# A change to a kernel

A Trainium2 kernel in Tile. Each change is traced through the code before it is run; then its result is given, and at the end why.

## The inputs

The reference program's inputs, by name, type and shape:

~~~text
L0_attn_x: float32 [8, 512, 512]
L0_attn_lora_start_indices: int32 [4]
L0_attn_Wq: float32 [512, 512]
L0_attn_Aq: float32 [4, 16, 512]
L0_attn_Bq: float32 [4, 512, 16]
L0_attn_Wk: float32 [512, 512]
L0_attn_Ak: float32 [4, 16, 512]
L0_attn_Bk: float32 [4, 512, 16]
L0_attn_Wv: float32 [512, 512]
L0_attn_Av: float32 [4, 16, 512]
L0_attn_Bv: float32 [4, 512, 16]
L0_attn_Wo: float32 [512, 512]
L0_attn_Ao: float32 [4, 16, 512]
L0_attn_Bo: float32 [4, 512, 16]
L0_ffn_ln1_w: float32 [512]
L0_ffn_ln2_w: float32 [512]
L0_ffn_Wq: float32 [512, 512]
L0_ffn_Wk: float32 [512, 512]
L0_ffn_Wv: float32 [512, 512]
L0_ffn_Wo: float32 [512, 512]
L0_ffn_A: float32 [512, 16]
L0_ffn_B: float32 [16, 2048]
L0_ffn_W_in_base: float32 [2048, 512]
L0_ffn_W_up_base: float32 [2048, 512]
L0_ffn_W_down: float32 [512, 2048]
~~~

## The kernel

This version passes the check below.

~~~python
from contextlib import ExitStack
import numpy as np
import concourse.bass as bass
import concourse.tile as tile
from concourse import mybir
from concourse.masks import make_identity
F32 = mybir.dt.float32
FPR = mybir.dt.float32r
F16 = mybir.dt.float16
BF = mybir.dt.bfloat16
I32 = mybir.dt.int32
AF = mybir.ActivationFunctionType
ALU = mybir.AluOpType
AX = mybir.AxisListType
ENG = mybir.EngineType
S, D, H, HD, FF, R, NA = 512, 512, 16, 32, 2048, 16, 4
SCALE = 1.0 / float(np.sqrt(np.float32(HD)))
PSHIFT = 10.0 * float(np.log(2.0)) * float(np.sqrt(HD)) / 2.0**14
NEG = -1.0e30
MUNIT = 2.0**14
PREP, DELAY = 2.0, 12.0
WE, MIDX, SLOT = 2.0, 3, 2
WX, WY, WO, WP, WL = 0.3, 1.1, 0.5, 1.0, 2.0
def attn_factory(tc, a, out, NB):
    nc = tc.nc
    V, A, P, T = nc.vector, nc.scalar, nc.gpsimd, nc.tensor
    def f(x):
        return x.bitcast(F32)
    def r(x):
        return x.bitcast(FPR)
    sb = tc.alloc_tile_pool(name="sb", bufs=1)
    ps = tc.alloc_tile_pool(name="ps", bufs=1, space=bass.MemoryType.PSUM)
    dr = tc.alloc_tile_pool(name="dr", bufs=1, space=bass.MemoryType.DRAM)
    cnt = [0]
    def nm(t):
        cnt[0] += 1
        return f"{t}_{cnt[0]}"
    def st(shape, dt, tag, bufs=1):
        return sb.tile(shape, dt, tag=tag, name=nm(tag), bufs=bufs)
    spare = {"on": True, "n": 0}
    def pt(shape, tag="s", bufs=4):
        if tag == "s" and spare["on"]:
            spare["n"] += 1
            tag, bufs = (("s", 4), ("acc0", 1), ("s", 4), ("acc1", 1), ("s", 4), ("gu", 1), ("s", 4))[spare["n"] % 7]
        return ps.tile(shape, F32, tag=tag, name=nm("p" + tag), bufs=bufs)
    def dt_(shape, dt, tag, bufs=1):
        return dr.tile(shape, dt, tag=tag, name=nm("d" + tag), bufs=bufs)
    load = nc.sync.dma_start
    state = {"pe": None}
    def PE(ins):
        state["pe"] = ins.ins
        return ins
    ident = st([128, 128], F32, "ident")
    make_identity(nc, ident)
    identb = st([128, 128], BF, "identb")
    V.tensor_copy(identb, ident)
    mq = st([128, 128], BF, "mq")
    P.memset(mq, 0.0)
    P.affine_select(out=mq, in_=mq, compare_op=ALU.is_ge, fill=NEG, base=0,
                    pattern=[[-1, 128]], channel_multiplier=1)
    mk = st([128, 128], BF, "mk")
    P.memset(mk, 0.0)
    P.affine_select(out=mk, in_=mk, compare_op=ALU.is_ge, fill=NEG, base=0,
                    pattern=[[1, 128]], channel_multiplier=-1)
    ones = st([128, 128], F32, "ones")
    V.memset(ones, 1.0)
    onesb = st([128, 128], BF, "onesb")
    V.memset(onesb, 1.0)
    identh = st([128, 128], F16, "identh")
    V.tensor_copy(identh, ident)
    nb = st([128, 18], F32, "nb")
    load(out=nb, in_=a["nb"])
    cos = st([128, 512], F32, "cos")
    load(out=cos, in_=a["cos"])
    sin = st([128, 512], F32, "sin")
    load(out=sin, in_=a["sin"])
    ln1 = st([128, 4], F32, "ln1")
    load(out=ln1, in_=a["ln1"])
    ln2 = st([128, 4], F32, "ln2")
    load(out=ln2, in_=a["ln2"])
    sc = st([128, 16], F32, "sc")
    NS = 4
    qst = [st([98, 2, 512], F16, f"qst{i}") for i in range(NS)]
    kst = [st([98, 2, 512], F16, f"kst{i}") for i in range(NS)]
    for i in range(NS):
        P.memset(kst[i][96:98], MUNIT)
    bmx = [st([128, 2, 4, 4], F32, f"bmx{i}") for i in range(2)]
    for i in range(2):
        P.memset(bmx[i], -3.0e38)
    vv = st([128, 4, 16, 66], F16, "vv")
    P.memset(vv[:, :, :, 32:33], 1.0)
    def small(shape=(128, 1), dt=F32, tag="sm"):
        n = int(np.prod(shape[1:]))
        return st(list(shape), dt, f"{tag}{n}", 6)
    def rsqrt(x, n):
        i = small((128, n), I32)
        V.tensor_single_scalar(i, x.bitcast(I32), 1, op=ALU.logical_shift_right)
        y = small((128, n), I32)
        V.tensor_scalar(y, i, -1.0, 1597463007.0, ALU.mult, ALU.add)
        y = y.bitcast(F32)
        for _ in range(3):
            t = small((128, n))
            V.scalar_tensor_tensor(t, y, -0.5, y, ALU.mult, ALU.mult)
            t2 = small((128, n))
            V.tensor_tensor(t2, t, x, ALU.mult)
            y2 = small((128, n))
            V.scalar_tensor_tensor(y2, t2, 1.5, y, ALU.add, ALU.mult)
            y = y2
        return y
    def pow2(x, dst, inv):
        V.tensor_single_scalar(dst.bitcast(I32), x.bitcast(I32), 0x7F800000, op=ALU.bitwise_and)
        V.tensor_scalar(inv.bitcast(I32), dst.bitcast(I32), -1.0, 2130706432.0, ALU.mult, ALU.add)
    def psum_all(cols, n):
        p = pt([128, 512])
        T.matmul(p[:, :n], ones, cols, start=True, stop=True)
        o = small((128, 1))
        V.tensor_reduce(o, p[:, :n], AX.X, ALU.add)
        return o
    def pmax_all(col):
        p = pt([128, 512])
        T.transpose(p[0:1, 0:128], col, ident)
        m = small((128, 1))
        V.tensor_reduce(m[0:1], p[0:1, 0:128], AX.X, ALU.max)
        p2 = pt([128, 512])
        T.matmul(p2[:, 0:1], ones[0:1, :], m[0:1], start=True, stop=True)
        o = small((128, 1))
        V.tensor_copy(o, p2[:, 0:1])
        return o
    def sqmax(x):
        t = small((128, 4))
        V.tensor_tensor(t, x, x, ALU.mult)
        m = small((128, 1))
        V.tensor_reduce(m, t, AX.X, ALU.max)
        return pmax_all(m)
    def rownorms(raw, lnw, m):
        p = pt([128, 512])
        for k in range(4):
            q = st([128, 512], BF, "sqb", 2)[:, 0:256]
            A.activation(q, raw[:, k], AF.Square, scale=1.0 if lnw is None else lnw[:, k : k + 1])
            T.matmul(p[:, 0:256], onesb, q, start=k == 0, stop=k == 3)
        V.tensor_reduce(m, p[:, 0:256], AX.X, ALU.max)
    def mm3(p, wh, wl, xh, xl, first, last):
        T.matmul(p, wh, xh, start=first, stop=False)
        T.matmul(p, wh, xl, start=False, stop=False)
        PE(T.matmul(p, wl, xh, start=False, stop=last))
    s_w1 = dt_([4, 2, 128, 2, 4, 256], F32, "w1")
    s_w2 = dt_([3, 2, 128, 2, 4, 256], F16, "w2")
    s_iu = dt_([16, 128, 2, 2, 4, 128], F16, "iu")
    s_wd = dt_([16, 128, 2, 512], F32, "wd")
    s_la = dt_([NA * 128, 512], F32, "la")
    s_lb = dt_([513, 512], F32, "lb")
    s_xn = [dt_([4, 128, 512], F32, f"xn{i}") for i in range(2)]
    sti = small((128, 4), I32)
    load(out=sti, in_=a["starts"])
    stf = small((128, 4))
    V.tensor_copy(stf, sti)
    bi = st([128, 8, 4], I32, "bi")
    P.iota(bi, pattern=[[1, 8], [0, 4]], base=0, channel_multiplier=0)
    bf = st([128, 8, 4], F32, "bf")
    V.tensor_copy(bf, bi)
    cmp_ = st([128, 8, 4], F32, "cmp")
    V.tensor_tensor(cmp_, bf, stf.unsqueeze(1).to_broadcast([128, 8, 4]), ALU.is_ge)
    cn = st([128, 8], F32, "cn")
    V.tensor_reduce(cn, cmp_, AX.X, ALU.add)
    V.tensor_scalar(cn, cn, -1.0, 0.0, ALU.add, ALU.max)
    V.tensor_scalar(cn, cn, float(NA - 1), None, ALU.min)
    pi = small((128, 1), I32)
    P.iota(pi, pattern=[[0, 1]], base=0, channel_multiplier=1)
    pf = small((128, 1))
    V.tensor_copy(pf, pi)
    ia = st([128, 8], F32, "ia")
    V.tensor_scalar(ia, cn, 128.0, pf, ALU.mult, ALU.add)
    idxa = st([128, 8], I32, "idxa")
    V.tensor_copy(idxa, ia)
    ib = st([128, 5, 8], F32, "ib")
    for j in range(5):
        V.tensor_scalar(ib[:, j], cn, nb[:, 13 + j : 14 + j], nb[:, 8 + j : 9 + j], ALU.mult, ALU.add)
    idxb = st([128, 5, 8], I32, "idxb")
    V.tensor_copy(idxb, ib)
    def gather(dst, src, col):
        P.indirect_dma_start(out=dst, out_offset=None, in_=src, in_offset=bass.IndirectOffsetOnAxis(ap=col, axis=0))
    vsq = st([128, 8], F32, "vsq")
    brow = st([128, 1], F32, "brow")
    V.memset(vsq, 0.0)
    def raw_w1(i, g, tag="iu"):
        raw = st([128, 4, 256], F32, tag, 2)
        load(out=raw, in_=a["w1"][i, g])
        return raw
    def prep_w1(i, g, raw):
        if i == 2:
            w = [st([128, 4, 256], F32, "hl", 4) for _ in range(2)]
        else:
            t = st([128, 2, 4, 256], F32, "xT" if i < 2 and g == 1 else "w", 2)
            w = [t[:, 0], t[:, 1]]
        A.copy(r(w[0]), raw)
        V.tensor_tensor(r(w[1]), raw, w[0], ALU.subtract)
        if i == 2:
            junk = st([128, 1024], BF, "t", 4)
            A.activation(junk, raw.rearrange("p k c -> p (k c)"), AF.Square,
                         accum_out=vsq[:, g : g + 1])
        return w
    def keep_w1(i, g, w):
        for z in range(2):
            load(out=s_w1[i, g][:, z], in_=w[z])
    def lora_raw():
        raw = st([128, 1024], F32, "hl", 4)
        load(out=raw, in_=a["la"])
        rb = [st([128, 512], F32, "y", 4) for _ in range(2)]
        for j in range(2):
            load(out=rb[j], in_=a["lb"][:, j])
        return raw, rb
    def prep_lora(raw, rb):
        hi = st([128, 1024], F32, "hl", 4)
        A.copy(r(hi), raw)
        lo = st([128, 1024], F32, "hl", 4)
        V.tensor_tensor(r(lo), raw, hi, ALU.subtract)
        dst = s_la.rearrange("(x p) c -> p x c", x=NA)
        for z, t in ((0, hi), (1, lo)):
            load(out=dst[:, :, 256 * z : 256 * z + 256], in_=t.rearrange("p (x c) -> p x c", x=NA))
        zt = st([128, 512], F32, "t", 4)
        V.memset(zt[0:1], 0.0)
        load(out=s_lb[512:513], in_=zt[0:1])
        for j in range(2):
            hb = st([128, 512], F32, "hq", 4)
            A.copy(r(hb), rb[j])
            lb = st([128, 512], F32, "hq", 4)
            V.tensor_tensor(r(lb), rb[j], hb, ALU.subtract)
            for h in range(2):
                for z, t in ((0, hb), (1, lb)):
                    q = (2 * j + h) * 128 + z * 64
                    load(out=s_lb[q : q + 64], in_=t[64 * h : 64 * h + 64])
    def lora_norms(raw, rb):
        q = st([128, 512], BF, "sqb", 2)
        A.activation(q, rb[0], AF.Square)
        bm = small((128, 8))
        for j in range(2):
            p = pt([128, 512])
            rows = slice(64 * j, 64 * j + 64)
            T.matmul(p, onesb[rows], q[rows], start=True, stop=True)
            V.tensor_reduce(bm[:, j : j + 1], p, AX.X, ALU.max)
        V.tensor_tensor(brow, bm[:, 0:1], bm[:, 1:2], ALU.max)
        rv = raw.rearrange("p (x c) -> p x c", c=64)
        for c0, n, col in ((32, 16, 2), (0, 32, 4)):
            junk = st([128, 1024], BF, "t", 4)
            A.activation(junk[:, 0 : 16 * n].rearrange("p (x c) -> p x c", x=16), rv[:, :, c0 : c0 + n], AF.Square,
                         accum_out=vsq[:, col : col + 1])
        junk = st([128, 1024], BF, "t", 4)
        A.activation(junk[0:64, 0:512], rb[1][0:64], AF.Square, accum_out=vsq[0:64, 3:4])
    vb2 = st([128, 1], F32, "vb2")
    qb2 = st([128, 1], F32, "qb2")
    def exps(ex, s, inv):
        V.tensor_scalar(ex[:, 0:1], inv, inv, SCALE, ALU.mult, ALU.mult)
        V.tensor_scalar(ex[:, 1:2], s, s, PSHIFT, ALU.mult, ALU.mult)
    def query_bound(m):
        w2 = small()
        V.tensor_reduce(w2, m, AX.X, ALU.max)
        ab = small()
        a2 = psum_all(vsq[:, 4:5], 1)
        V.tensor_tensor(ab, a2, brow[:, 0:1], ALU.mult)
        V.tensor_tensor(qb2, ab, w2, ALU.add)
        V.tensor_scalar(qb2, qb2, 4.2, 1e-30, ALU.mult, ALU.max)
    def value_bound():
        wv2 = psum_all(vsq[:, 0:2], 2)
        av2 = psum_all(vsq[:, 2:3], 1)
        bv2 = psum_all(vsq[:, 3:4], 1)
        ab2 = small()
        V.tensor_tensor(ab2, av2, bv2, ALU.mult)
        V.tensor_tensor(vb2, ab2, wv2, ALU.add)
        V.tensor_scalar(vb2, vb2, 2.0, 1e-30, ALU.mult, ALU.max)
    wa = st([128, 2, 4, 112], FPR, "wa")
    ah = st([128, 2, 4, 112], F16, "ah")
    bst = st([112, 1024], FPR, "bst")
    nsq = st([128, 32], F32, "nsq")
    p2 = st([128, 1], F32, "p2")
    i2 = st([128, 1], F32, "i2")
    kept = []
    def keep():
        while kept:
            keep_w1(*kept.pop(0))
            yield PREP
    def prep2():
        k = 0
        for i in range(3):
            for g in range(2):
                raw = st([128, 4, 256], F32, "wd", 2)
                load(out=raw, in_=a["w2"][i, g])
                rownorms(raw, ln1, nsq[:, k : k + 1])
                k += 1
                yield PREP
        b2 = small()
        V.tensor_reduce(b2, nsq[:, 0:6], AX.X, ALU.max)
        V.tensor_scalar(b2, b2, 1.05, 1e-30, ALU.mult, ALU.max)
        pow2(rsqrt(b2, 1), p2, i2)
        V.tensor_scalar(sc[:, 0:4], ln1, p2, 2.0**14, ALU.mult, ALU.mult)
        V.tensor_scalar(sc[:, 5:6], i2, 2.0**-10, None, ALU.mult)
        s7 = small()
        V.tensor_scalar(s7, p2, 2.0**7, None, ALU.mult)
        i7 = small()
        V.tensor_scalar(i7, i2, 2.0**-7, None, ALU.mult)
        exps(sc[:, 12:14], s7, i7)
        for i in range(3):
            for g in range(2):
                raw = st([128, 4, 256], F32, "wd", 2)
                load(out=raw, in_=a["w2"][i, g])
                for kk in range(4):
                    P.tensor_scalar(raw[:, kk], raw[:, kk], sc[:, kk : kk + 1], 1.0, ALU.mult, ALU.mult)
                w = st([128, 2, 4, 256], F16, "iu", 2)
                A.copy(w[:, 0], raw)
                V.tensor_tensor(w[:, 1], raw, w[:, 0], ALU.subtract)
                load(out=s_w2[i, g], in_=w)
                yield PREP
        a112 = st([128, 4, 112], F32, "t", 4)
        load(out=a112, in_=a["a112"])
        wps = pt([128, 4, 128])
        for kk in range(4):
            raw = st([128, 4, 256], F32, "hl", 4)
            rw = raw[:, 0:2].rearrange("p a b -> p (a b)")
            load(out=rw, in_=a["wo2"][:, kk])
            for c in range(4):
                T.matmul(wps[:, c, 0:112], rw[:, c * 128 : c * 128 + 128], a112[:, kk],
                         start=(kk == 0 and c == 0), stop=(kk == 3 and c == 3), skip_group_check=True)
        A.copy(wa[:, 0], wps[:, :, 0:112])
        V.tensor_tensor(wa[:, 1], wps[:, :, 0:112], f(wa[:, 0]), ALU.subtract)
        yield PREP
    def prep3():
        l2m = sqmax(ln2)
        a112 = st([128, 4, 112], F32, "t", 4)
        load(out=a112, in_=a["a112"])
        k = 0
        for q in range(16):
            raw = st([128, 4, 256], F32, "hl", 4)
            rf = raw.rearrange("p a b -> p (a b)")
            load(out=rf, in_=a["wiu"][q])
            junk = st([128, 1024], BF, "t", 4)
            A.activation(junk, rf, AF.Square, accum_out=nsq[:, k : k + 1])
            k += 1
            yield PREP
        junk = st([128, 1024], BF, "t", 4)
        A.activation(junk[:, 0:448], a112.rearrange("p a b -> p (a b)"), AF.Square, accum_out=nsq[:, k : k + 1])
        f2 = psum_all(nsq[:, 0:17], 17)
        b2 = small()
        V.tensor_scalar(b2, f2, l2m, 1e-30, ALU.mult, ALU.max)
        pow2(rsqrt(b2, 1), p2, i2)
        V.tensor_scalar(sc[:, 6:10], ln2, p2, 2.0**14, ALU.mult, ALU.mult)
        V.tensor_scalar(sc[:, 10:11], i2, 2.0**-25, None, ALU.mult)
        V.tensor_scalar(sc[:, 11:12], i2, i2, 2.0**-49, ALU.mult, ALU.mult)
        for kk in range(4):
            P.tensor_scalar(a112[:, kk], a112[:, kk], sc[:, 6 + kk : 7 + kk], 1.0, ALU.mult, ALU.mult)
        A.copy(ah[:, 0], a112)
        V.tensor_tensor(ah[:, 1], a112, ah[:, 0], ALU.subtract)
        raw = st([128, 4, 256], F32, "hl", 4)
        rb = raw.rearrange("p a b -> p (a b)")[0:112]
        load(out=rb, in_=a["bst"])
        o = st([128, 2, 512], F32, "hl", 4)
        oh = o.rearrange("p a b -> p (a b)")[0:112]
        A.copy(r(oh), rb)
        V.scalar_tensor_tensor(bst, oh, nb[0:112, 7:8], rb, ALU.mult, ALU.add)
        yield PREP
    def chain(*gens):
        for g in gens:
            yield from g
    def load_pair(p, dq, dk):
        q, k = qst[p % NS], kst[p % NS]
        for dst, src, order in ((q, dq, (0, 1, 0)), (k, dk, (0, 0, 1))):
            for i, hl in enumerate(order):
                load(out=dst[32 * i : 32 * i + 32], in_=src[hl].rearrange("(h x) t -> x h t", x=32))
    def maxima(p, ex):
        q, k = qst[p % NS], kst[p % NS]
        bm = bmx[p % 2]
        flat = bm.rearrange("p h g s -> p (h g s)")
        for i, grp in enumerate((((0, 3, 0),), ((1, 3, 0),), ((0, 0, 0), (0, 2, 128)), ((1, 0, 0), (1, 2, 128)),
                                 ((0, 1, 0), (1, 1, 256)))):
            ss = pt([128, 512])
            for j, (h, t, off) in enumerate(grp):
                n = 128 * (t + 1)
                T.matmul(ss[:, off : off + n], q[0:96, h, t * 128 : t * 128 + 128], k[0:96, h, 0:n],
                         start=j == 0, stop=False, skip_group_check=True)
                PE(T.matmul(ss[:, off + n - 128 : off + n], identb, mq, start=False, stop=off + n == 512,
                            skip_group_check=True))
            dst = (flat[:, 12:16], flat[:, 28:32], flat[:, 3:7], flat[:, 19:23], bm[:, :, 2, 0:2])[i]
            src = ss.rearrange("p (g c) -> p g c", g=4) if i < 4 else ss.rearrange("p (h g c) -> p h g c", h=2, g=2)
            V.tensor_reduce(dst, src, AX.X, ALU.max)
            if i < 4:
                yield
        mx = st([128, 8], F32, "mx", 2)
        V.tensor_reduce(mx, bm.rearrange("p h g s -> p (h g) s"), AX.X, ALU.max)
        m = st([128, 2, 2, 2], F32, "mneg", 2)
        V.tensor_scalar(m.rearrange("p h b a -> p h a b"), mx.rearrange("p (h a b) -> p h a b", h=2, a=2),
                        -1.0 / MUNIT, ex[:, 1:2], ALU.mult, ALU.add)
        m = m.rearrange("p h b a -> p (h b a)")
        n2 = st([128, 16], F16, "mpc", 2)
        V.tensor_copy(n2[:, 0:8], m)
        V.tensor_tensor(n2[:, 8:16], m, n2[:, 0:8], ALU.subtract)
        yield
        pp = pt([128, 512])
        PE(T.matmul(pp[0:16, 0:128], n2, identh, start=True, stop=True))
        ms = st([16, 128], F16, "ms", 2)
        A.copy(ms, pp[0:16, 0:128])
        for i in range(2):
            load(out=q[96 + i : 97 + i], in_=ms[8 * i : 8 * i + 8])
        yield
    def values(p, ex, O):
        q, k = qst[p % NS], kst[p % NS]
        pv = pt([128, 512], "pv", 1)
        grps = (((0, 0, 0),), ((1, 0, 0),), ((0, 1, 0), (0, 3, 384)), ((1, 1, 0), (1, 3, 384)),
                ((0, 2, 0), (1, 2, 256)))
        first = True
        def products(gi, grp, ph, pl):
            nonlocal first
            for h, kc, off in grp:
                hh = 2 * p + h
                for t in range(kc, 4):
                    o = off + (t - kc) * 128
                    bl = 4 * h + 3 - t
                    c = 65 * bl
                    whole = 65 if bl < 7 else 33
                    T.matmul(pv[:, c : c + whole], ph[:, o : o + 128], vv[:, kc, hh, 0:whole],
                             start=first, stop=False, skip_group_check=True)
                    first = False
                    if bl == 7:
                        T.matmul(pv[:, c : c + 32], ph[:, o : o + 128], vv[:, kc, hh, 33:65],
                                 start=False, stop=False, skip_group_check=True)
                    PE(T.matmul(pv[:, c : c + 33], pl[:, o : o + 128], vv[:, kc, hh, 0:33],
                                start=False, stop=gi == 4 and h == 1 and t == 3, skip_group_check=True))
        prev = None
        for gi, grp in enumerate(grps):
            ss = pt([128, 512])
            for h, kc, off in grp:
                n = 512 - 128 * kc
                T.matmul(ss[:, off : off + n], k[0:98, h, kc * 128 : kc * 128 + 128], q[0:98, h, kc * 128 : 512],
                         start=off == 0, stop=False, skip_group_check=True)
                PE(T.matmul(ss[:, off : off + 128], identb, mk, start=False, stop=off + n == 512,
                            skip_group_check=True))
            p32 = st([128, 512], F32, "p32", 2)
            A.activation(p32, ss, AF.Exp, scale=ex[:, 0:1])
            ph = st([128, 512], F16, "ph", 4)
            A.activation(ph, ss, AF.Exp, scale=ex[:, 0:1])
            pl = st([128, 512], F16, "pl", 4)
            V.tensor_tensor(pl, p32, ph, ALU.subtract)
            yield
            if prev is not None:
                products(*prev)
            prev = (gi, grp, ph, pl)
            if gi < 4:
                yield
        products(*prev)
        rec = st([128, 8], F32, "rec", 2)
        V.reciprocal(rec, bass.AP(pv.tensor, 32, ((512, 128), (65, 8))))
        blk = pv[:, 0:455].rearrange("p (b c) -> p b c", c=65)
        o = st([128, 8, 32], F32, "o", 2)
        A.copy(o, bass.AP(pv.tensor, 0, ((512, 128), (65, 8), (1, 32))))
        V.tensor_tensor(o[:, 0:7], o[:, 0:7], blk[:, :, 33:65], ALU.add)
        c0 = 64 * (p % 2)
        V.tensor_tensor(O[:, :, c0 : c0 + 64].rearrange("p t (j d) -> p j t d", j=2),
                        o.rearrange("p (j t) d -> p j t d", j=2),
                        rec.rearrange("p (j t) -> p j t", j=2).unsqueeze(3).to_broadcast([128, 2, 4, 32]), ALU.mult)
        yield
    def out_transposed(O, dst):
        p = pt([128, 512])
        for t in range(4):
            T.transpose(p[:, t * 128 : t * 128 + 128], O[:, 3 - t, :], ident)
        A.copy(r(dst[:, 0]), p)
        V.tensor_tensor(r(dst[:, 1]), p, dst[:, 0], ALU.subtract)
    def attention(src, ex, oT, mid, late):
        for p in range(3):
            load_pair(p, *src(p))
        x = chain(maxima(0, ex), maxima(1, ex))
        for _ in mid:
            yield WP
            for _ in range(MIDX):
                if next(x, 0) is None:
                    yield WX
        for _ in x:
            yield WX
        O = None
        x = iter(())
        behind_ = []
        for p in range(8):
            if p + 3 < 8:
                if p == 1:
                    for _ in late:
                        yield WP
                load_pair(p + 3, *src(p + 3))
            if p % 2 == 0:
                O = st([128, 4, 128], F32, "O", 2)
            x1 = x
            x = maxima(p + 2, ex) if p + 2 < 8 else iter(())
            for i, _ in enumerate(values(p, ex, O)):
                if i == SLOT:
                    next(x1, None)
                    for q in behind_:
                        out_transposed(*q)
                    behind_ = []
                if p == 0 and i % 2 == 1 and next(late, 0) is None:
                    yield WP
                if i % 2 == 0:
                    yield 0.4 * WY
                    next(x, None)
                yield 0.3 * WY
            if p % 2 == 1:
                oT.append(st([128, 2, 512], F32, "act", 4))
                behind_.append((O, oT[-1]))
                yield WO
        yield WE
        for q in behind_:
            out_transposed(*q)
    def stage1(b, xT):
        lg = st([128, 8, 4, 16], F32, "xt", 3)
        gather(lg.rearrange("p s j c -> p (s j c)"), s_la, idxa[:, b : b + 1])
        la = st([128, 2, 4, 176], F32, "la")
        for j, (c0, n) in enumerate(((0, 3), (48, 3), (96, 2), (128, 3))):
            P.tensor_copy(r(la.rearrange("p z k c -> p (z k) c")[:, :, c0 : c0 + 16 * n].rearrange("p s (n c) -> p s n c", n=n)),
                          r(lg[:, :, j].unsqueeze(2).to_broadcast([128, 8, n, 16])))
        lB = []
        for j in range(4):
            t = st([128, 512], F32, "lb", 4)
            gather(t, s_lb, idxb[:, j, b : b + 1])
            lB.append(t)
        xs = []
        pn = pt([128, 512])
        for k in range(4):
            if b == 0:
                xr = xraw[k]
            else:
                xr = st([128, 512], F32, "xt", 3)
                load(out=xr, in_=a["xT"][b, k * 128 : k * 128 + 128, :])
            x2 = st([128, 2, 512], F32, "act", 4)
            A.copy(r(x2[:, 0]), xr)
            V.tensor_tensor(r(x2[:, 1]), xr, x2[:, 0], ALU.subtract)
            xs.append(x2)
            q = st([128, 512], BF, "sqb", 2)
            A.activation(q, xr, AF.Square)
            T.matmul(pn, onesb, q, start=k == 0, stop=k == 3)
        xm = st([128, 1], F32, "xm", 2)
        V.tensor_reduce(xm, pn, AX.X, ALU.max)
        if b == 0:
            wqk = st([128, 4], F32, "wqk")
            first = {}
            for i, g in raws0:
                first[i, g] = prep_w1(i, g, raws0[i, g])
            for j, raw in enumerate(raws0.values()):
                rownorms(raw, None, wqk[:, j : j + 1])
            lora_norms(*lraw)
        def scale(bound, up):
            b2 = small()
            V.tensor_tensor(b2, xm, bound, ALU.mult)
            V.tensor_scalar(b2, b2, 1e-30, None, ALU.max)
            p = small()
            i = small()
            pow2(rsqrt(b2, 1), p, i)
            o = st([128, 2], F32, "sv", 4)
            V.tensor_scalar(o[:, 0:1], p, up, None, ALU.mult)
            V.tensor_scalar(o[:, 1:2], i, 1.0 / up, None, ALU.mult)
            return o
        if b == 0:
            query_bound(wqk)
        sq = scale(qb2, 2.0**12)
        ex = st([128, 2], F32, "ex", 2)
        exps(ex, sq[:, 0:1], sq[:, 1:2])
        def weights(i, g):
            if b == 0:
                w = first[i, g] if i < 2 else prep_w1(i, g, raw_w1(i, g))
                if i < 3:
                    kept.append((i, g, w))
                else:
                    keep_w1(i, g, w)
                return w
            w = st([128, 2, 4, 256], F32, "w", 2)
            load(out=w, in_=s_w1[i, g])
            return w[:, 0], w[:, 1]
        def project(i, g, dst):
            w = weights(i, g)
            res = []
            for j in range(2):
                p = pt([128, 512])
                cs = slice(j * 128, j * 128 + 128)
                for k in range(4):
                    mm3(p, r(w[0][:, k, cs]), r(w[1][:, k, cs]), r(xs[k][:, 0]), r(xs[k][:, 1]), k == 0, False)
                T.matmul(p, r(lB[i][:, g * 256 + j * 128 : g * 256 + j * 128 + 128]), r(L), start=False, stop=True)
                res.append(p)
                if j == 0:
                    yield
            pa, pb = res
            t1 = st([128, 512], F32, "t", 4)
            t2 = st([128, 512], F32, "t", 4)
            t3 = st([128, 512], F32, "t", 4)
            t4 = st([128, 512], F32, "t", 4)
            V.tensor_tensor(t1, pa, cos, ALU.mult)
            V.tensor_tensor(t3, pa, sin, ALU.mult)
            V.tensor_tensor(t2, pb, sin, ALU.mult)
            V.tensor_tensor(t4, pb, cos, ALU.mult)
            V.tensor_tensor(t1, t1, t2, ALU.subtract)
            V.tensor_tensor(t3, t3, t4, ALU.add)
            d = dt_([2, 128, 2, 512], F16, "bq", 8)
            for o12, o in ((0, t1), (1, t3)):
                hl = st([128, 2, 512], F16, "hq", 4)
                A.activation(hl[:, 0], o, AF.Copy, scale=sq[:, 0:1])
                V.scalar_tensor_tensor(hl[:, 1], o, sq[:, 0:1], hl[:, 0], ALU.mult, ALU.subtract)
                for z in range(2):
                    load(out=d[z][:, o12, :], in_=hl[:, z])
            dst[g] = d
            yield
        p = pt([128, 512])
        for k in range(4):
            mm3(p, r(la[:, 0, k, 0:128]), r(la[:, 1, k, 0:128]), r(xs[k][:, 0]), r(xs[k][:, 1]), k == 0, k == 3)
        lh = st([128, 512], F32, "t", 4)
        A.copy(r(lh), p)
        L = st([128, 512], F32, "L")
        V.scalar_tensor_tensor(r(L), lh, nb[:, 0:1], p, ALU.mult, ALU.add)
        yield WP
        dq = [None, None]
        dk = [None, None]
        for _ in chain(project(0, 0, dq), project(1, 0, dk)):
            yield 0.5 * WP
        wv = []
        for g in range(2):
            wv.append(weights(2, g))
        if b == 0:
            value_bound()
        sv = scale(vb2, 2.0**15)
        def value(t):
            p = pt([128, 512])
            ts = slice(t * 128, t * 128 + 128)
            for g in range(2):
                pg = p[:, g * 256 : g * 256 + 256]
                for k in range(4):
                    xh, xl = r(xs[k][:, 0, ts]), r(xs[k][:, 1, ts])
                    T.matmul(pg, xh, r(wv[g][0][:, k]), start=k == 0 and g == 0, stop=False, skip_group_check=True)
                    T.matmul(pg, xh, r(wv[g][1][:, k]), start=False, stop=False, skip_group_check=True)
                    T.matmul(pg, xl, r(wv[g][0][:, k]), start=False, stop=False, skip_group_check=True)
            T.matmul(p, r(L[:, ts]), r(lB[2]), start=False, stop=False, skip_group_check=True)
            PE(T.matmul(p, r(L[:, ts]), r(lB[3]), start=False, stop=True, skip_group_check=True))
            pr = p.rearrange("p (h d) -> p h d", d=32)
            A.activation(vv[:, t, :, 0:32], pr, AF.Copy, scale=sv[:, 0:1])
            V.scalar_tensor_tensor(vv[:, t, :, 33:65], pr, sv[:, 0:1], vv[:, t, :, 0:32], ALU.mult, ALU.subtract)
        def values_():
            for t in range(4):
                value(t)
                yield
        def late():
            yield from project(0, 1, dq)
            yield from project(1, 1, dk)
        def src(p):
            rows = slice((p % 4) * 64, (p % 4) * 64 + 64)
            return [d[p // 4].rearrange("z x o t -> z (x o) t")[:, rows] for d in (dq, dk)]
        oT = []
        yield from attention(src, ex, oT, values_(), late())
        lbo = st([128, 512], F32, "lb", 4)
        gather(lbo, s_lb, idxb[:, 4, b : b + 1])
        p = pt([128, 512])
        for k in range(4):
            mm3(p[0:48], r(la[:, 0, k, 128:176]), r(la[:, 1, k, 128:176]), r(oT[k][:, 0]), r(oT[k][:, 1]), k == 0, k == 3)
        lh = st([128, 512], F32, "t", 4)
        A.copy(r(lh[0:48]), p[0:48])
        Lo = st([128, 512], F32, "L")
        V.scalar_tensor_tensor(r(Lo[0:48]), lh[0:48], nb[0:48, 5:6], p[0:48], ALU.mult, ALU.add)
        wo = []
        for g in range(2):
            wo.append(weights(3, g))
        mv = st([128, 4, 2], F32, "mv", 2)
        ys = []
        yield WP
        for t in range(4):
            p = pt([128, 512])
            ts = slice(t * 128, t * 128 + 128)
            for g in range(2):
                pg = p[:, g * 256 : g * 256 + 256]
                for k in range(4):
                    xh, xl = r(oT[k][:, 0, ts]), r(oT[k][:, 1, ts])
                    T.matmul(pg, xh, r(wo[g][0][:, k]), start=k == 0 and g == 0, stop=False, skip_group_check=True)
                    T.matmul(pg, xh, r(wo[g][1][:, k]), start=False, stop=False, skip_group_check=True)
                    T.matmul(pg, xl, r(wo[g][0][:, k]), start=False, stop=False, skip_group_check=True)
            PE(T.matmul(p, r(Lo[0:48, ts]), r(lbo[0:48]), start=False, stop=True, skip_group_check=True))
            xt = st([128, 512], F32, "xt", 3)
            load(out=xt, in_=a["x"][b, ts, :])
            y = st([128, 512], F32, "y", 4)
            V.scalar_tensor_tensor(y, p, sv[:, 1:2], xt, ALU.mult, ALU.add)
            bn = small((128, 6))
            V.bn_stats(bn, y)
            V.bn_aggr(mv[:, t], bn)
            ys.append(y)
            yield WP
        rs, rr = norm_scales(mv, True)
        for t in range(4):
            y = ys[t]
            V.tensor_scalar(y, y, mv[:, t, 0:1], rs[:, t : t + 1], ALU.subtract, ALU.mult)
            load(out=s_xn[b % 2][t], in_=y)
            xh = st([128, 512], F32, "t", 4)
            A.activation(xh, y, AF.Copy, scale=rr[:, t : t + 1])
            p = pt([128, 4, 128])
            for c in range(4):
                T.transpose(p[:, c, :], xh[:, c * 128 : c * 128 + 128], ident)
            ts = slice(t * 128, t * 128 + 128)
            A.copy(xT[:, 0, :, ts], p)
            V.tensor_tensor(xT[:, 1, :, ts], p, xT[:, 0, :, ts], ALU.subtract)
            yield WL
    def norm_scales(mv, rms):
        ve = small((128, 4))
        V.tensor_scalar(ve, mv[:, :, 1], 1e-5, None, ALU.add)
        y = rsqrt(ve, 4)
        rs = st([128, 4], F32, "rs", 2)
        V.tensor_copy(rs, y)
        if not rms:
            return rs, None
        t = small((128, 4))
        V.tensor_tensor(t, rs, rs, ALU.mult)
        t2 = small((128, 4))
        V.tensor_tensor(t2, t, mv[:, :, 1], ALU.mult)
        t3 = small((128, 4))
        V.tensor_scalar(t3, t2, 1e-6, None, ALU.add)
        y = rsqrt(t3, 4)
        rr = st([128, 4], F32, "rr", 2)
        V.tensor_scalar(rr, y, 2.0**10, None, ALU.mult)
        return rs, rr
    def stage2(b, xT, U):
        def project(i, g, dst):
            w = st([128, 2, 4, 256], F16, "w", 2)
            load(out=w, in_=s_w2[i, g])
            for j in range(2):
                p = pt([128, 512])
                cs = slice(j * 128, j * 128 + 128)
                for k in range(4):
                    mm3(p, w[:, 0, k, cs], w[:, 1, k, cs], xT[:, 0, k], xT[:, 1, k], k == 0, k == 3)
                hl = st([128, 2, 512], F16, "hq", 4)
                A.activation(hl[:, 0], p, AF.Copy, scale=2.0**-17)
                V.scalar_tensor_tensor(hl[:, 1], p, 2.0**-17, hl[:, 0], ALU.mult, ALU.subtract)
                d = dt_([2, 128, 512], F16, "bk", 16)
                for z in range(2):
                    load(out=d[z], in_=hl[:, z])
                dst.append(d)
                yield
        dq, dk = [], []
        for _ in chain(project(0, 0, dq), project(1, 0, dk)):
            yield 0.5 * WP
        wv = []
        for g in range(2):
            w = st([128, 2, 4, 256], F16, "w", 2)
            load(out=w, in_=s_w2[2, g])
            wv.append(w)
        def value(t):
            p = pt([128, 512])
            ts = slice(t * 128, t * 128 + 128)
            for g in range(2):
                pg = p[:, g * 256 : g * 256 + 256]
                for k in range(4):
                    xh, xl = xT[:, 0, k, ts], xT[:, 1, k, ts]
                    T.matmul(pg, xh, wv[g][:, 0, k], start=k == 0 and g == 0, stop=False, skip_group_check=True)
                    T.matmul(pg, xh, wv[g][:, 1, k], start=False, stop=False, skip_group_check=True)
                    PE(T.matmul(pg, xl, wv[g][:, 0, k], start=False, stop=k == 3 and g == 1, skip_group_check=True))
            pr = p.rearrange("p (h d) -> p h d", d=32)
            A.activation(vv[:, t, :, 0:32], pr, AF.Copy, scale=2.0**-14)
            V.scalar_tensor_tensor(vv[:, t, :, 33:65], pr, 2.0**-14, vv[:, t, :, 0:32], ALU.mult, ALU.subtract)
        def values_():
            for t in range(4):
                value(t)
                yield
        def late():
            yield from project(0, 1, dq)
            yield from project(1, 1, dk)
        oT = []
        yield from attention(lambda p: [d[p // 2][:, (p % 2) * 64 : (p % 2) * 64 + 64] for d in (dq, dk)], sc[:, 12:14], oT, values_(), late())
        p = pt([128, 512])
        for k in range(4):
            mm3(p[0:112], wa[:, 0, k], wa[:, 1, k], r(oT[k][:, 0]), r(oT[k][:, 1]), k == 0, k == 3)
        th = st([128, 512], F32, "t", 4)
        A.activation(th[0:112], p[0:112], AF.Tanh, scale=sc[0:112, 5:6])
        yield WP
        p = pt([128, 512])
        for k in range(4):
            mm3(p[0:112], ah[:, 0, k], ah[:, 1, k], xT[:, 0, k], xT[:, 1, k], k == 0, k == 3)
        u = st([128, 512], F32, "t", 4)
        V.scalar_tensor_tensor(u[0:112], th[0:112], 0.1, p[0:112], ALU.mult, ALU.mult)
        uh = st([128, 512], F32, "t", 4)
        A.copy(r(uh[0:112]), u[0:112])
        V.scalar_tensor_tensor(U, uh[0:112], nb[0:112, 6:7], u[0:112], ALU.mult, ALU.add)
        yield WP
    def chunk(b, hf, fc):
        iu = st([128, 2, 2, 4, 128], F16, "iu", 2)
        wd = st([128, 2, 512], F32, "wd", 2)
        if b == 0 and hf == 0:
            raw = st([128, 4, 256], F32, "hl", 4)
            load(out=raw, in_=a["wiu"][fc].rearrange("p (k c) -> p k c", k=4))
            for kk in range(4):
                P.tensor_scalar(raw[:, kk], raw[:, kk], sc[:, 6 + kk : 7 + kk], 1.0, ALU.mult, ALU.mult)
            src = raw.rearrange("p k (i c) -> p i k c", i=2)
            A.copy(iu[:, :, 0], src)
            V.tensor_tensor(iu[:, :, 1], src, iu[:, :, 0], ALU.subtract)
            load(out=s_iu[fc], in_=iu)
            raw = st([128, 512], F32, "t", 4)
            load(out=raw, in_=a["wd"][fc])
            A.copy(r(wd[:, 0]), raw)
            V.tensor_tensor(r(wd[:, 1]), raw, wd[:, 0], ALU.subtract)
            load(out=s_wd[fc], in_=wd)
        else:
            load(out=iu, in_=s_iu[fc])
            load(out=wd, in_=s_wd[fc])
        return iu, wd
    def stage3(b, xT, U):
        for hf in range(2):
            yield from mlp_half(b, hf, xT, U)
    def mlp_half(b, hf, xT, U):
        acc = [pt([128, 512], f"acc{t}", 1) for t in range(2)]
        prev = None
        hs = slice(hf * 256, hf * 256 + 256)
        def down(fc, gh, gl, wd):
            for tt in range(2):
                ts = slice(tt * 128, tt * 128 + 128)
                p = acc[tt]
                T.matmul(p, gh[:, ts], r(wd[:, 0]), start=fc == 0, stop=False)
                T.matmul(p, gh[:, ts], r(wd[:, 1]), start=False, stop=False)
                T.matmul(p, gl[:, ts], r(wd[:, 0]), start=False, stop=fc == 15)
                yield 0.65
        nxt = chunk(b, hf, 0)
        for fc in range(16):
            iu, wd = nxt
            br = slice(0, 48) if fc < 8 else slice(64, 112)
            bc = slice((fc % 8) * 128, (fc % 8) * 128 + 128)
            p = pt([128, 2, 256], "gu", 1)
            for i in range(2):
                for k in range(4):
                    xh, xl = xT[:, 0, k, hs], xT[:, 1, k, hs]
                    T.matmul(p[:, i], iu[:, i, 0, k], xh, start=k == 0 and i == 0, stop=False, skip_group_check=True)
                    T.matmul(p[:, i], iu[:, i, 0, k], xl, start=False, stop=False, skip_group_check=True)
                    T.matmul(p[:, i], iu[:, i, 1, k], xh, start=False, stop=i == 1 and k == 3,
                             skip_group_check=True)
                    yield 0.33
                if i == 0:
                    T.matmul(p[:, 0], bst[br, bc], U[br, hs], start=False, stop=False, skip_group_check=True)
                    yield 0.11
            th = st([128, 256], F32, "th", 2)
            A.activation(th, p[:, 0], AF.Tanh, scale=sc[:, 10:11])
            w = st([128, 256], F32, "gw", 2)
            V.scalar_tensor_tensor(w, th, 1.0, p[:, 0], ALU.add, ALU.mult)
            g = st([128, 256], F32, "gg", 2)
            V.scalar_tensor_tensor(g, w, sc[:, 11:12], p[:, 1], ALU.mult, ALU.mult)
            gh = st([128, 256], FPR, "gh", 2)
            A.copy(gh, g)
            gl = st([128, 256], FPR, "gl", 2)
            V.tensor_tensor(gl, g, f(gh), ALU.subtract)
            if prev is not None:
                yield from down(*prev)
            prev = (fc, gh, gl, wd)
            if fc < 15:
                nxt = chunk(b, hf, fc + 1)
        yield from down(*prev)
        mv = st([128, 4, 2], F32, "mv", 2)
        V.memset(mv, 1.0)
        zs = []
        for t in range(2):
            xt = st([128, 512], F32, "xt", 3)
            load(out=xt, in_=s_xn[b % 2][2 * hf + t])
            z = st([128, 512], F32, "y", 4)
            V.scalar_tensor_tensor(z, xt, 2.0, acc[t], ALU.mult, ALU.add)
            bn = small((128, 6))
            V.bn_stats(bn, z)
            V.bn_aggr(mv[:, t], bn)
            zs.append(z)
        rs, _ = norm_scales(mv, False)
        for t in range(2):
            V.tensor_scalar(zs[t], zs[t], mv[:, t, 0:1], rs[:, t : t + 1], ALU.subtract, ALU.mult)
            load(out=out[b, hf * 256 + t * 128 : hf * 256 + t * 128 + 128, :], in_=zs[t])
        yield 0.5
    hist = []
    last = {}
    def step(gen):
        end = nc.cur_bb.bb.instructions[-1]
        share = next(gen, None)
        new = nc.cur_bb.bb.instructions
        k = len(new) - 1
        seen = set()
        while new[k] is not end:
            if new[k].engine not in seen:
                seen.add(new[k].engine)
                last[new[k].engine] = new[k]
            k -= 1
        hist.append(dict(last))
        return share
    def behind(gen, marks, engines):
        with ExitStack() as es:
            for e in engines:
                if e in marks:
                    es.enter_context(tc.issue_after(marks[e]))
            return next(gen, None)
    def run(main, filler, slack, engines, due=0.0):
        while True:
            share = step(main)
            if share is None:
                return filler
            due += share
            while filler is not None and due > 0.0:
                c = behind(filler, hist[-slack] if len(hist) >= slack else {}, engines)
                if c is None:
                    filler = None
                else:
                    due -= c
    lraw = lora_raw()
    xraw = []
    for k in range(4):
        t = st([128, 512], F32, "xt" if k < 2 else "O", 3 if k < 2 else 2)
        load(out=t, in_=a["xT"][0, k * 128 : k * 128 + 128, :])
        xraw.append(t)
    raws0 = {(i, g): raw_w1(i, g, "wd" if g else "iu") for g in range(2) for i in range(2)}
    prep_lora(*lraw)
    filler = None
    for b in range(NB):
        xT = st([128, 2, 4, 512], F16, "xT", 2)
        U = st([112, 512], FPR, "U", 2)
        if b == 0:
            for gen, fill in ((stage1(b, xT), chain(keep(), prep2())), (stage2(b, xT, U), prep3())):
                left = run(gen, fill, 3, (ENG.PE, ENG.Activation, ENG.SP), -DELAY)
                for _ in left or ():
                    pass
        else:
            filler = run(chain(stage1(b, xT), stage2(b, xT, U)), filler, 3, (ENG.PE,))
            for _ in filler or ():
                pass
        spare["on"] = False
        filler = stage3(b, xT, U)
    for _ in filler:
        pass
    for p in (dr, ps, sb):
        p.release()
def host(inp):
    g = {k[3:]: np.asarray(v) for k, v in inp.items()}
    x = g["attn_x"]
    nbatch = x.shape[0]
    ar = {"x": np.ascontiguousarray(x), "xT": np.ascontiguousarray(x.transpose(0, 2, 1))}
    ar["starts"] = np.ascontiguousarray(np.broadcast_to(g["attn_lora_start_indices"][None, :], (128, NA)))
    perm = np.array([(8 * gg + h) * 32 + 2 * i + o for gg in range(2) for o in range(2) for h in range(8) for i in range(16)])
    def tileT(w, cols=None):
        t = w.T if cols is None else w.T[:, cols]
        t = t.reshape(4, 128, 2, 256)
        return np.ascontiguousarray(t.transpose(2, 1, 0, 3))
    ar["w1"] = np.stack([tileT(g["attn_Wq"], perm), tileT(g["attn_Wk"], perm), tileT(g["attn_Wv"]), tileT(g["attn_Wo"])])
    ar["w2"] = np.stack([tileT(g["ffn_Wq"]), tileT(g["ffn_Wk"]), tileT(g["ffn_Wv"])])
    la = np.stack([g["attn_A" + c] for c in "qkvo"], axis=1)
    la = la.reshape(NA, 64, 4, 128).transpose(3, 0, 2, 1)
    ar["la"] = np.ascontiguousarray(la).reshape(128, NA, 256)
    bq, bk, bv, bo = [g["attn_B" + c].transpose(0, 2, 1) for c in "qkvo"]
    lb = np.stack([bq[:, :, perm], bk[:, :, perm], bv, bo], axis=2)
    ar["lb"] = np.ascontiguousarray(lb.reshape(64, 2, 2, 512).transpose(2, 0, 1, 3)).reshape(128, 2, 512)
    ar["ln1"] = np.ascontiguousarray(g["ffn_ln1_w"].reshape(4, 128).T)
    ar["ln2"] = np.ascontiguousarray(g["ffn_ln2_w"].reshape(4, 128).T)
    ar["wo2"] = np.ascontiguousarray(g["ffn_Wo"].reshape(4, 128, 512).transpose(1, 0, 2))
    a112 = np.zeros((128, 4, 112), np.float32)
    at = g["ffn_A"].reshape(4, 128, 16).transpose(1, 0, 2)
    bst = np.zeros((112, 1024), np.float32)
    for s in range(3):
        for z in range(2):
            a112[:, :, 64 * z + 16 * s : 64 * z + 16 * s + 16] = at
            bst[64 * z + 16 * s : 64 * z + 16 * s + 16] = g["ffn_B"][:, 1024 * z : 1024 * z + 1024]
    ar["a112"], ar["bst"] = a112, bst
    wi = g["ffn_W_in_base"].reshape(16, 128, 4, 128)
    wu = g["ffn_W_up_base"].reshape(16, 128, 4, 128)
    wiu = np.stack([wi, wu], axis=1)
    ar["wiu"] = np.ascontiguousarray(wiu.transpose(0, 4, 3, 1, 2)).reshape(16, 128, 1024)
    ar["wd"] = np.ascontiguousarray(g["ffn_W_down"].T.reshape(16, 128, 512))
    nb = np.zeros((128, 18), np.float32)
    def low(col, *rows):
        for q in rows:
            nb[q : q + 16, col] = -1.0
    low(0, 16, 64, 112)
    low(5, 16)
    low(6, 16, 80)
    low(7, 32, 96)
    nb[:, 8:13] = 512.0
    for col, parts in enumerate((((0, 0, 0), (16, 0, 0), (32, 0, 1)), ((48, 1, 0), (64, 1, 0), (80, 1, 1)),
                                 ((96, 2, 0), (112, 2, 0)), ((96, 2, 1),), ((0, 3, 0), (16, 3, 0), (32, 3, 1)))):
        for q, j, z in parts:
            nb[q : q + 16, 8 + col] = j * 128 + z * 64 + np.arange(16)
            nb[q : q + 16, 13 + col] = 16.0
    ar["nb"] = nb
    inv = np.float32(10000.0) ** (-np.arange(0, HD, 2, dtype=np.float32) / np.float32(HD))
    ang = np.arange(S, dtype=np.float32)[:, None] * inv.astype(np.float32)[None, :]
    for n, fn in (("cos", np.cos), ("sin", np.sin)):
        t = fn(ang.astype(np.float64)).astype(np.float32).T
        ar[n] = np.ascontiguousarray(np.tile(t, (8, 1)))
    return ar
def build(nc, shapes):
    a = {n: nc.dram_tensor(f"in_{n}", s, mybir.dt.from_np(d), kind="ExternalInput").ap() for n, (s, d) in shapes.items()}
    NB = shapes["x"][0][0]
    out = nc.dram_tensor("out", (NB, S, D), F32, kind="ExternalOutput").ap()
    with tile.TileContext(nc, schedule_with_timeline_sim=True) as tc:
        attn_factory(tc, a, out, NB)
def kernel(**inputs):
    import concourse.bacc as bacc
    from concourse.bass_utils import run_bass_kernel_spmd
    ar = host(inputs)
    nc = bacc.Bacc("TRN2", target_bir_lowering=False, num_devices=1)
    build(nc, {n: (v.shape, v.dtype) for n, v in ar.items()})
    r = run_bass_kernel_spmd(nc, [{f"in_{n}": v for n, v in ar.items()}], core_ids=[0])
    return r.results[0]["out"]
~~~

## The check

Each version is built for the chip and then run in the instruction-level simulator with its race detector on. The run must end, and the outputs must be finite and agree with the reference within bounds. A version can fail by a data race, a semaphore race, a deadlock, NaN or inf, wrong values, a read of memory that it has not written, or a refusal by the build. The simulator fills memory that was never written with NaN and refuses most reads of bytes that still belong to an earlier tile. Tile gives a tile its slot at its first write; tiles of one tag take their slots in the order in which the code first writes them, while other ready work may be reordered; a deadlock over slots is found when the kernel is built.

## Change 1, to the kernel above

~~~diff
--- before.py
+++ after.py
@@ -12,6 +12,7 @@
 AF = mybir.ActivationFunctionType
 ALU = mybir.AluOpType
 AX = mybir.AxisListType
+DBG = 0
 ENG = mybir.EngineType
 S, D, H, HD, FF, R, NA = 512, 512, 16, 32, 2048, 16, 4
 SCALE = 1.0 / float(np.sqrt(np.float32(HD)))
@@ -479,7 +480,7 @@
             if p + 3 < 8:
                 if p == 1:
                     for _ in late:
-                        yield WP
+                        yield 0.5 * WP
                 load_pair(p + 3, *src(p + 3))
             if p % 2 == 0:
                 O = st([128, 4, 128], F32, "O", 2)
@@ -492,7 +493,7 @@
                         out_transposed(*q)
                     behind_ = []
                 if p == 0 and i % 2 == 1 and next(late, 0) is None:
-                    yield WP
+                    yield 0.5 * WP
                 if i % 2 == 0:
                     yield 0.4 * WY
                     next(x, None)
@@ -849,7 +850,7 @@
         for t in range(2):
             xt = st([128, 512], F32, "xt", 3)
             load(out=xt, in_=s_xn[b % 2][2 * hf + t])
-            z = st([128, 512], F32, "y", 4)
+            z = st([128, 512], F32, "z", 2)
             V.scalar_tensor_tensor(z, xt, 2.0, acc[t], ALU.mult, ALU.add)
             bn = small((128, 6))
             V.bn_stats(bn, z)
@@ -882,15 +883,18 @@
                     es.enter_context(tc.issue_after(marks[e]))
             return next(gen, None)
     def run(main, filler, slack, engines, due=0.0):
+        tot=[0]
         while True:
             share = step(main)
             if share is None:
+                if DBG: print('left', due, filler is None, tot)
                 return filler
-            due += share
+            due += share; tot[0] += share
             while filler is not None and due > 0.0:
                 c = behind(filler, hist[-slack] if len(hist) >= slack else {}, engines)
                 if c is None:
                     filler = None
+                    if DBG: print('filler done at', tot)
                 else:
                     due -= c
     lraw = lora_raw()
~~~

### Trace

1. Hunks in order. (a) `DBG = 0`: a module constant, no memory. (b) In `attention`, p == 1: the `late` drain yields 0.5 instead of 1.0. (c) p == 0: the same for odd `i`. Both alter only when `run` advances the filler. (d) In `mlp_half`, `z` moves from tag `y` (4 bufs) to a new tag `z`, 2 bufs of [128, 512] F32. (e) `run`: a list `tot`, two guarded prints, an accumulation.

2. Hunk e. `tot[0] += share` follows the `None` return, and both prints sit behind `if DBG`. `tot` is a local list indexed in place, so no name is unbound. No instruction is emitted.

3. Space for tag `z`: 2 x 2048 = 4096 B per partition. Is it there?
   - Constants, cos, sin and sc: 6624. qst/kst 16384, bmx 256, vv 8448: 31712. `sm` tags 768 and index tiles with vsq/brow 864: 33344.
   - iu 8192, hl 16384, xT 16384, w 16384, t 8192, y 8192, hq 8192, sqb 2048: 117312.
   - vb2/qb2 64, wa 3584, ah 1792, bst 4096, nsq/p2/i2 192, wd 8192: 135232.
   - mx/mneg/mpc 192, ms 512, p32 4096, ph/pl 8192, rec 64, o 2048, O 4096, act 16384, xt 6144: 176960.
   - la 5632, lb 8192, xm/wqk/sv/ex 288, L 2048, mv/rs/rr 192, th/gw/gg/gh/gl 10240, U 4096: 207648.
   - With z: 211744. The Trainium skill's SBUF page gives 224 KiB less 16 KiB of scratch, about 208 KiB = 212992. That leaves about 1,200 B: tight, but it fits. Anything `make_identity` or the builder reserves is not printed.

4. Lifetime of z. Each half first writes z0, z1 by `V.scalar_tensor_tensor(z, xt, 2.0, acc[t], ...)`, normalises them in place and stores them to `out`. The next half's z0 waits only for that earlier store, so two slots suffice. Every byte read was written in the same half; the operands keep shape and memory.

5. Does the tag move matter at the new timing? Filler cost per half: 16 x (2.64 + 0.11 + 1.30) + 0.5 = 65.3. Stage 1 shares at b >= 1: projections 3, values 7.6, late 2, eight pairs x 5.5 = 44, WO and WE 4, giving 60.6; then 1 after `wo`, then 1 per t. The first half's tail lands near 65.3, while `ys` holds four `y` tiles. In tag `y` that would have been a slot conflict; in tag `z` none exists.

6. Other tags at that spot. Main holds one `mv`; the filler's tail takes the other and frees it within its step. `rs`: the tail takes one of two. `xt` (3) and `sm` tiles are consumed inside single steps on both sides. `acc0`/`acc1` belong to the filler alone once `spare["on"]` is False.

7. Block 0, `keep()`: it ends if `kept` is empty at a resume. Due starts at -12. Before p = 0 the shares are 3 + 7.6 = 10.6; i = 0 adds 0.77; i = 1 adds 0.5, then 0.33: 12.2, so the first pop comes here. `kept` then has (0,0), (1,0), (2,0), (2,1), (0,1), five entries. (1,1) is appended at i = 5, after roughly 3 more units, whereas the sixth pop needs 10. No early end.

8. Do the stores in `keep()` still precede the writes reusing those slots? `weights(3, g)` needs the two `w` slots, and the first main `xT` write needs one of the slots of (0,1) and (1,1). Six pops cost 12, done by about 24 of shares; `weights(3, g)` comes at 60.6. `value()` reads of tag `hl` also precede prep2's reuse (cost past 36).

9. prep2 with `keep()` before it totals 12 + 12 + 12 + 2 = 38. Stage 1 supplies 73.6 - 12 = 61.6, so it finishes before `weights(3, g)` at 48.6 and its `iu` raws. prep3 needs 34 against stage 2's 61.6 - 12 = 49.6; its long-held `a112` occupies one of four `t` slots and is gone before `th`.

10. Blocks after the first: filler 130.6 against 73.6 + 61.6 = 135.2. It still finishes inside, and `for _ in filler or ()` drains any remainder before `stage3(b)` is made. `s_xn[b % 2]` separates main's writes from the filler's reads. `issue_after` marks come from `hist`, always earlier instructions, so no edge points forward.

11. Weighing: no fault is found. The riskiest new item is tag `z`, for space and for its tail near four live `y` tiles; the 211744 B total and `st([128, 512], F32, "z", 2)` close these. Values do not change, only order. The forecast is a pass, with the narrow space margin as the residual doubt.

Verdict before the run: it passes the check (chance of passing: 88 in 100).

### Result

The version passed the check.

## Why change 1 passed

A near version deadlocked:

~~~text
DeadlockException: Deadlock detected!
Tile mv_2047_9153 (needed by I-9154, InstMemset from kernel.py::848) is waiting for a slot of tag 'mv' of pool 'sb' (bufs=2); all of that tag's slots are held by mv_1533_6671, mv_1555_6839.
Tile wd_1630_7074 (needed by I-7076, InstDMACopy from kernel.py::797) is waiting for a slot of tag 'wd' of pool 'sb' (bufs=2); all of that tag's slots are held by wd_1578_6888, wd_1618_7006.
Tile w_1651_7199 (needed by I-7200, InstDMACopy from kernel.py::739) is waiting for a slot of tag 'w' of pool 'sb' (bufs=2); all of that tag's slots are held by w_1632_7094, w_1639_7143.
[cut]
~~~

From that version to this one:

~~~diff
--- before.py
+++ after.py
@@ -851,5 +851,5 @@
             xt = st([128, 512], F32, "xt", 3)
             load(out=xt, in_=s_xn[b % 2][2 * hf + t])
-            z = st([128, 512], F32, "y", 4)
+            z = st([128, 512], F32, "z", 2)
             V.scalar_tensor_tensor(z, xt, 2.0, acc[t], ALU.mult, ALU.add)
             bn = small((128, 6))
~~~

The weakest place is the first MLP half's tail, emitted by `run` between stage 1's steps. Each half costs 16 x 4.05 = 64.8 before the tail. At b >= 1 the main shares now reach 61.6 after the `wo` step, then 62.6, 63.6, 64.6 and 65.6 after each `y`. So the tail comes at 65.6, with all four `ys` alive. With the former `yield WP` in `late`, the shares were 2 higher: the tail came after y1, and four `y` slots held y0, y1, z0 and z1. That protected the passing kernel.

With `z = st([128, 512], F32, "y", 4)` at the new timing, z0 needs y0's slot. y0 is freed only after main's `norm_scales`, whose 4-column `small` tiles and `rs` come later in code order than the tail's own. The tail's wait for z0. That closes a cycle.

`z = st([128, 512], F32, "z", 2)` breaks it. The near version differs in that line alone and deadlocked. Its message shows `mv` with both slots held by mv_1533_6671 and mv_1555_6839, likely main's and the first tail's, and mv_2047_9153, likely the second tail's, waiting. The `wd` and `w` waits are likely consequences. The part naming `y` is likely cut. The deciding rule, first writes of one tag in code order, is the check's statement.

On a chip. No chip run of this version is shown, and a pass in the simulator leaves that open.

The trace in hindsight. The forecast was right. Step 5 decided it: 60.6, plus 1 after `wo`, plus 4 gives 65.6, past the 64.8 at which the tail is due, with four `y` tiles live. It foresaw the conflict in tag `y`, though it did not write out the cycle through the `small` and `rs` order. The sums of step 3 recount to 207648 and 211744 B with small tiles padded to 32 B; the result settles that the build found room. Steps 7 to 9 recount too: the first pop at 12.2, prep2 with `keep()` at 38, prep3 at 34. Step 3 left `make_identity` and builder reserves open as unprinted.

To carry over. When yield shares that interleave two generators change, recount how many tiles of each shared tag one side holds when the other allocates, and follow the first-write order of the small tags that follow. A separate tag removes such a cycle if its bytes fit.
